# A change to a kernel

A Trainium2 kernel in Tile for eight cores. Each change is traced through the code before it is run; then its result is given, and at the end why.

## The inputs

From the reference program:

~~~python
kernel_name = 'mk_flamingo_gated_d1_seqx_r4_356c52'
~~~

The reference program's inputs, by name, type and shape, before any split over the cores:

~~~text
x: bfloat16 [32, 128, 512]
ctx_2048: bfloat16 [32, 128, 512]
g_xattn: bfloat16 [1]
g_ffn: bfloat16 [1]
L0_xattn_q_w: bfloat16 [512, 512]
L0_xattn_q_b: bfloat16 [512]
L0_xattn_k_w: bfloat16 [512, 512]
L0_xattn_k_b: bfloat16 [512]
L0_xattn_v_w: bfloat16 [512, 512]
L0_xattn_v_b: bfloat16 [512]
L0_xattn_k_img_w: bfloat16 [512, 512]
L0_xattn_k_img_b: bfloat16 [512]
L0_xattn_v_img_w: bfloat16 [512, 512]
L0_xattn_v_img_b: bfloat16 [512]
L0_xattn_o_w: bfloat16 [512, 512]
L0_xattn_o_b: bfloat16 [512]
L0_xattn_norm_q_w: bfloat16 [512]
L0_xattn_norm_k_w: bfloat16 [512]
L0_xattn_norm_k_img_w: bfloat16 [512]
L0_ffn_W_fc: bfloat16 [2048, 512]
L0_ffn_W_proj: bfloat16 [512, 2048]
~~~

## The kernel

This version passes the check below.

~~~python
import numpy as np
import concourse.tile as tile
from concourse import mybir
from concourse.masks import make_identity
F32 = mybir.dt.float32
BF16 = mybir.dt.bfloat16
ALU = mybir.AluOpType
ACTF = mybir.ActivationFunctionType
AX = mybir.AxisListType
ALL = ("core_a", "core_b", "hbm")
P = 128
NB = 4
D = 512
HID = 2048
ET_ = mybir.EngineType
SCALE = 1.0 / float(np.sqrt(32.0))
def input_shard_spec():
    return {
        "x": (ALL, None, None),
        "ctx_2048": (ALL, None, None),
        "L0_ffn_W_fc": (ALL, None),
        "L0_ffn_W_proj": (None, ALL),
    }
def kernel(tc, ins, outs):
    nc = tc.nc
    out = outs[0]
    x, ctx = ins["x"], ins["ctx_2048"]
    with (
        tc.sbuf_pool(name="const", bufs=1) as cp,
        tc.sbuf_pool(name="work", bufs=2) as wp,
        tc.psum_pool(name="ps", bufs=1) as pp,
        tc.manual_schedule(engines={ET_.PE, ET_.DVE, ET_.Activation, ET_.Pool}),
    ):
        def hp_tile(shape, name):
            return pp.tile(shape, F32, name=name, tag="hp", bufs=2)
        def u_tile(shape, name):
            return pp.tile(shape, F32, name=name, tag="u", bufs=1)
        def s_tile(shape, name):
            return pp.tile(shape, F32, name=name, tag="s", bufs=4)
        def tp_tile(shape, name, dt=BF16):
            return pp.tile(shape, dt, name=name, tag="tp", bufs=1)
        ctx2 = ctx.rearrange("b t d -> (b t) d")
        xv = x.rearrange("b t d -> t b d")
        ctxT = [cp.tile([P, 4, 256], BF16, name=f"ctxT{h}") for h in range(2)]
        wT = {nm: cp.tile([P, 4, 512], BF16, name="wT_" + nm) for nm in ("k_img_w", "v_img_w", "q_w", "o_w")}
        x_sb = [cp.tile([P, 2, D], BF16, name=f"x_sb{h}") for h in range(2)]
        wf = cp.tile([P, 2, 8, 64], BF16, name="wf")
        wpj = cp.tile([P, 4, 4, 64], BF16, name="wpj")
        wname = {"k": "k_img_w", "q": "q_w", "v": "v_img_w", "o": "o_w"}
        def load_wT(k):
            nc.sync.dma_start_transpose(out=wT[wname[k]][:], in_=ins["L0_xattn_" + wname[k]][:, :])
        vb_bc = cp.tile([P, D], BF16, name="vb_bc")
        ob_bc = cp.tile([P, D], BF16, name="ob_bc")
        nc.sync.dma_start_transpose(out=ctxT[0][:], in_=ctx2[0:256, :])
        nc.scalar.dma_start(out=wf[:], in_=ins["L0_ffn_W_fc"].rearrange("(j p) (g e) -> p j g e", p=P, e=64))
        nc.scalar.preload_act_table_set("natural_log_exp_and_others")
        nc.scalar.dma_start(out=x_sb[0][:], in_=xv[:, 0:2, :])
        load_wT("k")
        load_wT("q")
        nc.sync.dma_start(out=wpj[:], in_=ins["L0_ffn_W_proj"].rearrange("(c p) (g e) -> p c g e", p=P, e=64))
        load_wT("v")
        nc.sync.dma_start(out=vb_bc[:], in_=ins["L0_xattn_v_img_b"][None, :].to_broadcast((P, D)))
        nc.sync.dma_start(out=x_sb[1][:], in_=xv[:, 2:4, :])
        nc.sync.dma_start_transpose(out=ctxT[1][:], in_=ctx2[256:512, :])
        load_wT("o")
        nc.sync.dma_start(out=ob_bc[:], in_=ins["L0_xattn_o_b"][None, :].to_broadcast((P, D)))
        vrow = [cp.tile([4, P], BF16, name="vrow0"), cp.tile([12, P], BF16, name="vrow1")]
        for t, k, nm in ((0, 0, "k_img_b"), (1, 2, "norm_k_img_w"), (1, 1, "norm_q_w"), (1, 0, "q_b")):
            nc.gpsimd.dma_start(out=vrow[t][4 * k : 4 * k + 4, :], in_=ins["L0_xattn_" + nm].rearrange("(c p) -> c p", p=P))
        ident = cp.tile([P, P], BF16, name="ident")
        make_identity(nc, ident[:])
        g_sb = cp.tile([P, 2], BF16, name="g_sb")
        nc.gpsimd.dma_start(out=g_sb[:, 0:1], in_=ins["g_xattn"][None, :].to_broadcast((P, 1)))
        nc.gpsimd.dma_start(out=g_sb[:, 1:2], in_=ins["g_ffn"][None, :].to_broadcast((P, 1)))
        warm = cp.tile([P, 512], BF16, name="warm")
        nc.vector.memset(warm[:], 0.0)
        ones = cp.tile([P, P], BF16, name="ones")
        nc.vector.memset(ones[:], 1.0)
        wps = s_tile([P, 512], "warm")
        for k in range(12):
            nc.tensor.matmul(wps[:], lhsT=warm[:, 0:P], rhs=warm[:], start=True, stop=True)
        inv32 = cp.tile([P, 1], F32, name="inv32")
        nc.vector.memset(inv32[:], 1.0 / 32.0)
        eps_ln = cp.tile([P, 1], F32, name="eps_ln")
        nc.vector.memset(eps_ln[:], 1e-5)
        eps_rms = cp.tile([P, 1], F32, name="eps_rms")
        nc.vector.memset(eps_rms[:], 1e-6)
        eps_ffn = cp.tile([P, 1], F32, name="eps_ffn")
        nc.vector.memset(eps_ffn[:], float(np.finfo(np.float32).eps))
        Ms = []
        for b in range(NB):
            m = cp.tile([P, 4, P], BF16, name=f"M{b}")
            nc.vector.memset(m[:], 0.0)
            Ms.append(m)
        kbias = cp.tile([P, 4], F32, name="kbias")
        kbw = cp.tile([P, 4], F32, name="kbw")
        vec = cp.tile([P, 12], F32, name="vec")
        wqk = cp.tile([P, 4], F32, name="wqk")
        tg = cp.tile([P, 2], F32, name="tg")
        obt = cp.tile([P, D], F32, name="obt")
        x1 = [cp.tile([P, D], F32, name=f"x1_{b}") for b in range(NB)]
        xnT = [cp.tile([P, 4, 256], BF16, name=f"xnT{h}") for h in range(2)]
        kT = [cp.tile([P, 4, 256], BF16, name=f"kT{h}") for h in range(2)]
        qT = [cp.tile([P, 4, 256], BF16, name=f"qT{h}") for h in range(2)]
        V = [cp.tile([P, D], BF16, name=f"V{b}") for b in range(NB)]
        xn2T = [cp.tile([P, 4, P], BF16, name=f"xn2T{b}") for b in range(NB)]
        o_sb = [cp.tile([P, D], BF16, name=f"o_sb{b}") for b in range(NB)]
        mine1 = cp.tile([P, 2, 4, P], BF16, name="mine1")
        mine2 = cp.tile([P, 2, 4, P], BF16, name="mine2")
        every1 = cp.tile([P, 8, 1024], BF16, name="every1")
        every2 = cp.tile([P, 8, 1024], BF16, name="every2")
        W1 = every1[:].rearrange("p r (j c h) -> p r j c h", j=2, c=4)
        W2 = every2[:].rearrange("p r (j d) -> p r j d", j=2)
        def vectors(t):
            n = 4 if t == 0 else 12
            vps = tp_tile([P, n], "vps")
            nc.tensor.transpose(vps[:], vrow[t][:], ident[:n, :n])
            nc.vector.tensor_copy(out=(kbias if t == 0 else vec)[:], in_=vps[:])
            if t == 1:
                nc.vector.scalar_tensor_tensor(out=wqk[:], in0=vec[:, 4:8], scalar=SCALE, in1=vec[:, 8:12], op0=ALU.mult, op1=ALU.mult)
                nc.vector.tensor_tensor(out=kbw[:], in0=wqk[:], in1=kbias[:], op=ALU.mult)
        def gates():
            nc.scalar.activation(out=tg[:], in_=g_sb[:], func=ACTF.Exp, scale=2.0)
            nc.vector.tensor_scalar(out=tg[:], in0=tg[:], scalar1=1.0, scalar2=None, op0=ALU.add)
            nc.vector.reciprocal(out=tg[:], in_=tg[:])
            nc.vector.tensor_scalar(out=tg[:], in0=tg[:], scalar1=-2.0, scalar2=1.0, op0=ALU.mult, op1=ALU.add)
            nc.vector.tensor_scalar(out=obt[:], in0=ob_bc[:], scalar1=tg[:, 0:1], scalar2=None, op0=ALU.mult)
        def residual(b):
            nc.gpsimd.tensor_tensor(out=x1[b][:], in0=x_sb[b // 2][:, b % 2, :], in1=obt[:], op=ALU.add)
        def rstd_of(dst, src, eps, scale=1.0):
            nc.scalar.activation(out=dst, in_=src, func=ACTF.Ln, bias=eps, scale=scale)
            nc.scalar.activation(out=dst, in_=dst, func=ACTF.Exp, scale=-0.5)
        def ln_stats(src):
            st = wp.tile([P, 6], F32, name="st", tag="st", bufs=4)
            nc.vector.bn_stats(out=st[:], in_=src)
            mv = wp.tile([P, 2], F32, name="mv", tag="mv", bufs=4)
            nc.vector.bn_aggr(out=mv[:], in_=st[:])
            return mv
        def ln_rstd(mv):
            rs = wp.tile([P, 1], F32, name="rs", tag="rs", bufs=4)
            rstd_of(rs[:], mv[:, 1:2], eps_ln[:])
            return mv, rs
        def ln_apply(src, mv, rs):
            xn = wp.tile([P, D], BF16, name="xn", tag="xn", bufs=2)
            nc.vector.tensor_scalar(out=xn[:], in0=src, scalar1=mv[:, 0:1], scalar2=rs[:], op0=ALU.subtract, op1=ALU.mult)
            return xn
        def transpose_to(dst, src, on_act):
            tp = tp_tile([P, 4, P], "tp")
            for dk in range(4):
                nc.tensor.transpose(tp[:, dk, :], src[:, dk * P : (dk + 1) * P], ident[:])
            if on_act:
                nc.scalar.activation(out=dst, in_=tp[:], func=ACTF.Copy)
            else:
                nc.vector.tensor_copy(out=dst, in_=tp[:])
        def proj_mm(w, src, o2, alloc, name):
            ps = alloc([P, 2, 256], name + "ps")
            for o1 in range(2):
                ob = 2 * o2 + o1
                for dk in range(4):
                    nc.tensor.matmul(ps[:, o1, :], lhsT=w[:, dk, ob * P : (ob + 1) * P], rhs=src[:, dk, :], start=dk == 0, stop=dk == 3)
            return ps
        def pair_tile(name):
            return wp.tile([P, 4, 256], BF16, name=name, tag=name, bufs=2 if name == "sq" else 1)
        def k_sq(ps, o2, sq):
            for o1 in range(2):
                ob = 2 * o2 + o1
                nc.scalar.activation(out=sq[:, ob, :], in_=ps[:, o1, :], func=ACTF.Square, bias=kbias[:, ob : ob + 1])
        def k_w(ps, o2, kw):
            for o1 in range(2):
                ob = 2 * o2 + o1
                nc.scalar.activation(out=kw[:, ob, :], in_=ps[:, o1, :], func=ACTF.Identity, bias=kbw[:, ob : ob + 1], scale=wqk[:, ob : ob + 1])
        def q_b(ps, o2, qb):
            for o1 in range(2):
                ob = 2 * o2 + o1
                nc.scalar.activation(out=qb[:, ob, :], in_=ps[:, o1, :], func=ACTF.Identity, bias=vec[:, ob : ob + 1])
        def square(pb):
            sq = pair_tile("sq")
            nc.vector.tensor_tensor(out=sq[:], in0=pb[:], in1=pb[:], op=ALU.mult)
            return sq
        def sumsq(sq, alloc):
            ssq = alloc([P, 256], "ssq", F32) if alloc is tp_tile else alloc([P, 256], "ssq")
            for ob in range(4):
                nc.tensor.matmul(ssq[:], lhsT=ones[:], rhs=sq[:, ob, :], start=ob == 0, stop=ob == 3)
            return ssq
        def rms(ssq):
            lnr = wp.tile([P, 256], F32, name="lnr", tag="lnr", bufs=2)
            nc.scalar.activation(out=lnr[:], in_=ssq[:], func=ACTF.Ln, bias=eps_rms[:], scale=1.0 / D)
            r = wp.tile([P, 256], BF16, name="r", tag="r", bufs=2)
            nc.scalar.activation(out=r[:], in_=lnr[:], func=ACTF.Exp, scale=-0.5)
            return r
        def scaled(dst, pb, r):
            nc.vector.tensor_tensor(out=dst[:], in0=pb[:], in1=r[:].unsqueeze(1).to_broadcast((P, 4, 256)), op=ALU.mult)
        def v_proj(b, alloc):
            h, t = b // 2, b % 2
            ps = alloc([P, 512], "vps")
            for dk in range(4):
                nc.tensor.matmul(ps[:], lhsT=ctxT[h][:, dk, t * P : (t + 1) * P], rhs=wT["v_img_w"][:, dk, :], start=dk == 0, stop=dk == 3)
            return ps
        def v_out(b, ps):
            nc.vector.tensor_tensor(out=V[b][:], in0=ps[:], in1=vb_bc[:], op=ALU.add)
        def bc(t):
            return t[:].unsqueeze(2).to_broadcast((P, 16, 64))
        def tern_act(w, pfx, func):
            t = wp.tile([P, 16, 64], BF16, name=pfx, tag=pfx, bufs=1)
            nc.scalar.activation(out=t[:], in_=w[:].rearrange("p a g e -> p (a g) e"), func=func)
            return t
        def tern_scale(w, pfx):
            w3 = w[:].rearrange("p a g e -> p (a g) e")
            asum = wp.tile([P, 16], F32, name=pfx + "as", tag=pfx + "as", bufs=1)
            nc.vector.tensor_reduce(out=asum[:], in_=w3, axis=AX.X, op=ALU.add, apply_absolute_value=True)
            sc = wp.tile([P, 16], BF16, name=pfx + "s", tag=pfx + "s", bufs=1)
            nc.vector.tensor_scalar(out=sc[:], in0=asum[:], scalar1=1.0 / 64.0, scalar2=1e-8, op0=ALU.mult, op1=ALU.max)
            th = wp.tile([P, 16], F32, name=pfx + "th", tag=pfx + "th", bufs=1)
            nc.vector.tensor_scalar(out=th[:], in0=sc[:], scalar1=0.501953125, scalar2=None, op0=ALU.mult)
            return sc, th
        def tern_mask(ab, th):
            nc.vector.tensor_tensor(out=ab[:], in0=ab[:], in1=bc(th), op=ALU.is_gt)
        def tern_signed(sg, sc):
            nc.gpsimd.tensor_tensor(out=sg[:], in0=sg[:], in1=bc(sc), op=ALU.mult)
        def tern_value(ab, sg, eng):
            eng.tensor_tensor(out=ab[:], in0=ab[:], in1=sg[:], op=ALU.mult)
        def mine_of(q, mine, proj, j):
            qv = q[:].rearrange("p (j g) e -> p j (g e)", j=4 if proj else 2)
            tp = tp_tile([P, 4, P], "tpw")
            for c in range(4):
                src = qv[:, c, j * P : (j + 1) * P] if proj else qv[:, j, c * P : (c + 1) * P]
                nc.tensor.transpose(tp[:, c, :], src, ident[:])
            nc.scalar.activation(out=mine[:, j], in_=tp[:], func=ACTF.Copy)
        def scores(b):
            h, tok = b // 2, slice((b % 2) * P, (b % 2 + 1) * P)
            sts = [s_tile([P, 4, P], "S") for _ in range(4)]
            for ob in range(4):
                for i in range(4):
                    r = slice(32 * i, 32 * i + 32)
                    nc.tensor.matmul(sts[i][:, ob, :], lhsT=qT[h][r, ob, tok], rhs=kT[h][r, ob, tok], start=True, stop=True, tile_position=(32 * i, 0))
            return sts
        def maxes(b, sts):
            for i in range(4):
                nc.vector.tensor_reduce(out=Ms[b][:, :, 32 * i : 32 * i + 1], in_=sts[i][:], axis=AX.X, op=ALU.max, negate=True)
        def neg_max(b):
            tp = tp_tile([P, 4, P], "tpm")
            for ob in range(4):
                nc.tensor.transpose(tp[:, ob, :], Ms[b][:, ob, :], ident[:])
            negm = wp.tile([P, 4, P], BF16, name="negm", tag="negm", bufs=2)
            nc.vector.tensor_copy(out=negm[:], in_=tp[:])
            return negm
        def probs(b, negm):
            h, tok = b // 2, slice((b % 2) * P, (b % 2 + 1) * P)
            E = wp.tile([P, 4, 4, P], BF16, name="E", tag="E", bufs=2)
            sts = [s_tile([P, 4, P], "ST") for _ in range(4)]
            for i in range(4):
                nc.tensor.matmul(sts[i][:], lhsT=ones[32 * i : 32 * i + 1, :], rhs=negm[32 * i : 32 * i + 1, :, :], start=True, stop=False, tile_position=(32 * i, 0), skip_group_check=True)
            for ob in range(4):
                for i in range(4):
                    r = slice(32 * i, 32 * i + 32)
                    nc.tensor.matmul(sts[i][:, ob, :], lhsT=kT[h][r, ob, tok], rhs=qT[h][r, ob, tok], start=False, stop=True, tile_position=(32 * i, 0), skip_group_check=True)
            for i in range(4):
                nc.scalar.activation(out=E[:, i], in_=sts[i][:], func=ACTF.Exp)
            return E
        def weighted(b, E):
            L = tp_tile([P, 4, P], "L", F32)
            UT = u_tile([P, 4, P], "UT")
            for i in range(4):
                r = slice(32 * i, 32 * i + 32)
                nc.tensor.matmul(L[r, :, :], lhsT=ones[:, 0:32], rhs=E[:, i], start=True, stop=True, tile_position=(0, 32 * i))
            for ob in range(4):
                for i in range(4):
                    r = slice(32 * i, 32 * i + 32)
                    hd = ob * 4 + i
                    nc.tensor.matmul(UT[r, ob, :], lhsT=V[b][:, 32 * hd : 32 * hd + 32], rhs=E[:, i, ob, :], start=True, stop=True, tile_position=(0, 32 * i))
            rL = wp.tile([P, 4, P], F32, name="rL", tag="rL", bufs=2)
            nc.scalar.activation(out=rL[:], in_=L[:], func=ACTF.Ln)
            nc.scalar.activation(out=rL[:], in_=rL[:], func=ACTF.Exp, scale=-1.0)
            return UT, rL
        def normalise(UT, rL):
            aT = wp.tile([P, 4, P], BF16, name="aT", tag="aT", bufs=2)
            nc.vector.tensor_tensor(out=aT[:], in0=UT[:], in1=rL[:], op=ALU.mult)
            return aT
        def o_proj(b, aT):
            op = u_tile([P, 512], "op")
            for ob in range(4):
                nc.tensor.matmul(op[:], lhsT=aT[:, ob, :], rhs=wT["o_w"][:, ob, :], start=ob == 0, stop=ob == 3)
            return op
        def o_res(b, op):
            nc.vector.scalar_tensor_tensor(out=x1[b][:], in0=op[:], scalar=tg[:, 0:1], in1=x1[b][:], op0=ALU.mult, op1=ALU.add)
        hs, h2s, r2s = {}, {}, {}
        def ffn_in(b, parts, eng):
            if b not in hs:
                hs[b] = wp.tile([P, 16, P], BF16, name="h", tag="h", bufs=3)
                h2s[b] = wp.tile([P, 16, P], BF16, name="h2", tag="h2", bufs=2)
            h, h2 = hs[b], h2s[b]
            for q in parts:
                hp = hp_tile([P, 4, P], "hp")
                for k in range(4):
                    kk = 4 * q + k
                    for dk in range(4):
                        nc.tensor.matmul(hp[:, k, :], lhsT=W1[:, kk // 2, kk % 2, dk, :], rhs=xn2T[b][:, dk, :], start=dk == 0, stop=dk == 3)
                hr = wp.tile([P, 4, P], BF16, name="hr", tag="hr", bufs=3)
                nc.scalar.activation(out=hr[:], in_=hp[:], func=ACTF.Relu)
                sl = slice(4 * q, 4 * q + 4)
                nc.vector.tensor_tensor(out=h[:, sl, :], in0=hr[:], in1=hr[:], op=ALU.mult)
                eng.tensor_tensor(out=h2[:, sl, :], in0=h[:, sl, :], in1=h[:, sl, :], op=ALU.mult)
        def ffn_rms(b):
            h2 = h2s[b]
            ssq = hp_tile([P, P], "fssq")
            for k in range(16):
                g = k % 4
                nc.tensor.matmul(ssq[32 * g : 32 * g + 32, :], lhsT=ones[:, 0:32], rhs=h2[:, k, :], start=k < 4, stop=k >= 12, tile_position=(0, 32 * g))
            ssb = wp.tile([P, P], F32, name="ssb", tag="ssb", bufs=2)
            nc.vector.tensor_copy(out=ssb[:], in_=ssq[:])
            return ssb
        def ffn_r2(b, ssb):
            sp = tp_tile([P, 1], "sp", F32)
            nc.tensor.matmul(sp[:], lhsT=ssb[:], rhs=inv32[:], start=True, stop=True)
            r = wp.tile([P, 1], F32, name="r2", tag="r2", bufs=4)
            rstd_of(r[:], sp[:], eps_ffn[:], scale=1.0 / HID)
            nc.vector.tensor_tensor(out=r[:], in0=r[:], in1=tg[:, 1:2], op=ALU.mult)
            r2s[b] = r
        def ffn_mm(b, y, lo, hi, ks):
            for kk in ks:
                nc.tensor.matmul(y[:], lhsT=hs[b][:, kk, :], rhs=W2[:, kk // 2, kk % 2, lo:hi], start=kk == 0, stop=kk == 15)
        def ffn_out(b, y, lo, hi):
            nc.vector.scalar_tensor_tensor(out=o_sb[b][:, lo:hi], in0=y[:], scalar=r2s[b][:], in1=x1[b][:, lo:hi], op0=ALU.mult, op1=ALU.add)
        wk, wq = wT["k_img_w"], wT["q_w"]
        ab1 = tern_act(wf, "ab1", ACTF.Abs)
        sc1, th1 = tern_scale(wf, "w1")
        mv = [ln_stats(x_sb[0][:, t, :]) for t in range(2)]
        ln = [ln_rstd(mv[t]) for t in range(2)]
        vectors(0)
        sg1 = tern_act(wf, "sg1", ACTF.Sign)
        xn = [ln_apply(x_sb[0][:, t, :], *ln[t]) for t in range(2)]
        kp = [proj_mm(wk, ctxT[0], 0, s_tile, "k"), proj_mm(wk, ctxT[0], 1, s_tile, "k")]
        ksq = pair_tile("sq")
        k_sq(kp[0], 0, ksq)
        k_sq(kp[1], 1, ksq)
        tern_signed(sg1, sc1)
        vectors(1)
        for t in range(2):
            transpose_to(xnT[0][:, :, t * P : (t + 1) * P], xn[t], False)
        kw = pair_tile("kw")
        k_w(kp[0], 0, kw)
        tern_mask(ab1, th1)
        qp = [proj_mm(wq, xnT[0], 0, s_tile, "q")]
        ssq = sumsq(ksq, tp_tile)
        qp.append(proj_mm(wq, xnT[0], 1, s_tile, "q"))
        kr = rms(ssq)
        qb = pair_tile("qb")
        q_b(qp[0], 0, qb)
        k_w(kp[1], 1, kw)
        q_b(qp[1], 1, qb)
        tern_value(ab1, sg1, nc.vector)
        scaled(kT[0], kw, kr)
        vp = v_proj(0, u_tile)
        qsq = square(qb)
        v_out(0, vp)
        kp = [proj_mm(wk, ctxT[1], 0, hp_tile, "k")]
        ssq = sumsq(qsq, tp_tile)
        qr = rms(ssq)
        mv = [ln_stats(x_sb[1][:, t, :]) for t in range(2)]
        ln = [ln_rstd(mv[t]) for t in range(2)]
        kp.append(proj_mm(wk, ctxT[1], 1, hp_tile, "k"))
        scaled(qT[0], qb, qr)
        ksq = pair_tile("sq")
        kw = pair_tile("kw")
        k_sq(kp[0], 0, ksq)
        k_sq(kp[1], 1, ksq)
        k_w(kp[0], 0, kw)
        k_w(kp[1], 1, kw)
        with tc.collective(replica_groups=[list(range(8))], shared_outs=[every1[:], every2[:]], sems=2) as cc:
            s1, s2 = cc.sems
            st = scores(0)
            maxes(0, st)
            for j in range(2):
                mine_of(ab1, mine1, False, j)
            cc.remote_dma_broadcast_einops(every1[:], mine1[:].rearrange("p j c h -> p (j c h)"), remote_sem=s1, repeat="R p f -> S p R f")
            vp = v_proj(1, u_tile)
            negm = neg_max(0)
            E = probs(0, negm)
            xn = [ln_apply(x_sb[1][:, t, :], *ln[t]) for t in range(2)]
            v_out(1, vp)
            ssq = sumsq(ksq, hp_tile)
            for t in range(2):
                transpose_to(xnT[1][:, :, t * P : (t + 1) * P], xn[t], False)
            ab2 = tern_act(wpj, "ab2", ACTF.Abs)
            sg2 = tern_act(wpj, "sg2", ACTF.Sign)
            st = scores(1)
            sc2, th2 = tern_scale(wpj, "w2")
            tern_signed(sg2, sc2)
            UT, rL = weighted(0, E)
            kr = rms(ssq)
            maxes(1, st)
            qp = [proj_mm(wq, xnT[1], 0, hp_tile, "q"), proj_mm(wq, xnT[1], 1, hp_tile, "q")]
            qb = pair_tile("qb")
            q_b(qp[0], 0, qb)
            q_b(qp[1], 1, qb)
            negm = neg_max(1)
            aT = normalise(UT, rL)
            E = probs(1, negm)
            o_mm = o_proj(0, aT)
            qsq = square(qb)
            gates()
            tern_mask(ab2, th2)
            residual(0)
            tern_value(ab2, sg2, nc.gpsimd)
            residual(1)
            o_res(0, o_mm)
            mv = ln_stats(x1[0][:])
            ssq = sumsq(qsq, hp_tile)
            qr = rms(ssq)
            ln = ln_rstd(mv)
            scaled(kT[1], kw, kr)
            scaled(qT[1], qb, qr)
            vp = v_proj(2, hp_tile)
            xn = ln_apply(x1[0][:], *ln)
            v_out(2, vp)
            st = scores(2)
            transpose_to(xn2T[0][:], xn, True)
            maxes(2, st)
            UT, rL = weighted(1, E)
            for j in range(2):
                mine_of(ab2, mine2, True, j)
            cc.remote_dma_broadcast_einops(every2[:], mine2[:].rearrange("p j c h -> p (j c h)"), remote_sem=s2, repeat="R p f -> S p R f")
            cc.wait_inc(s1, 16, acquire=[every1[:]])
            cc.wait_inc(s2, 16, acquire=[every2[:]])
        residual(2)
        residual(3)
        pieces = {(0, 0): (0, D), (1, 0): (0, D), (2, 0): (0, D), (3, 0): (0, 256), (3, 1): (256, 512)}
        rcv = {k: cp.tile([P, 8, hi - lo], BF16, name=f"rcv{k[0]}{k[1]}") for k, (lo, hi) in pieces.items()}
        outv = out.rearrange("(r b) t d -> t r b d", r=8)
        with tc.collective(replica_groups=[list(range(8))], shared_outs=[t[:] for t in rcv.values()], sems=len(pieces)) as cc:
            sem = dict(zip(pieces, cc.sems))
            def emit(b, c, y):
                lo, hi = pieces[b, c]
                ffn_out(b, y, lo, hi)
                cc.remote_dma_broadcast_einops(rcv[b, c][:], o_sb[b][:, lo:hi], remote_sem=sem[b, c], repeat="R p f -> S p R f")
            ffn_in(0, (0, 1), nc.gpsimd)
            negm = neg_max(2)
            aT = normalise(UT, rL)
            E = probs(2, negm)
            o_mm = o_proj(1, aT)
            o_res(1, o_mm)
            mv = ln_stats(x1[1][:])
            ffn_in(0, (2,), nc.gpsimd)
            ln = ln_rstd(mv)
            xn = ln_apply(x1[1][:], *ln)
            st = scores(3)
            vp = v_proj(3, u_tile)
            v_out(3, vp)
            maxes(3, st)
            UT, rL = weighted(2, E)
            ffn_in(0, (3,), nc.gpsimd)
            transpose_to(xn2T[1][:], xn, True)
            ffn_in(1, (0,), nc.gpsimd)
            negm = neg_max(3)
            aT = normalise(UT, rL)
            E = probs(3, negm)
            o_mm = o_proj(2, aT)
            o_res(2, o_mm)
            mv = ln_stats(x1[2][:])
            ffn_in(1, (1, 2), nc.gpsimd)
            ssb = ffn_rms(0)
            ln = ln_rstd(mv)
            xn = ln_apply(x1[2][:], *ln)
            UT, rL = weighted(3, E)
            ffn_in(1, (3,), nc.gpsimd)
            ffn_r2(0, ssb)
            transpose_to(xn2T[2][:], xn, True)
            aT = normalise(UT, rL)
            o_mm = o_proj(3, aT)
            o_res(3, o_mm)
            mv = ln_stats(x1[3][:])
            ffn_in(2, (0, 1), nc.gpsimd)
            ln = ln_rstd(mv)
            xn = ln_apply(x1[3][:], *ln)
            y = u_tile([P, 512], "y")
            ffn_mm(0, y, 0, D, range(0, 16))
            emit(0, 0, y)
            ssb = ffn_rms(1)
            transpose_to(xn2T[3][:], xn, True)
            ffn_in(2, (2, 3), nc.gpsimd)
            ffn_r2(1, ssb)
            y = s_tile([P, 512], "y")
            ffn_mm(1, y, 0, D, range(0, 16))
            emit(1, 0, y)
            ffn_in(3, (0, 1, 2, 3), nc.vector)
            ssb = ffn_rms(2)
            ffn_r2(2, ssb)
            y = s_tile([P, 512], "y")
            ffn_mm(2, y, 0, D, range(0, 16))
            emit(2, 0, y)
            ssb = ffn_rms(3)
            y = s_tile([P, 256], "y3")
            ffn_mm(3, y, 0, 256, range(0, 8))
            ffn_r2(3, ssb)
            ffn_mm(3, y, 0, 256, range(8, 16))
            emit(3, 0, y)
            y = s_tile([P, 256], "y3")
            ffn_mm(3, y, 256, 512, range(0, 16))
            emit(3, 1, y)
            for k in pieces:
                cc.wait_inc(sem[k], 16, acquire=[rcv[k][:]])
        for k, (lo, hi) in pieces.items():
            nc.sync.dma_start(out=outv[:, :, k[0], lo:hi], in_=rcv[k][:])
~~~

## The check

Each version is built for the chip and then run in the instruction-level simulator with its race detector on. The run must end, and the outputs must be finite and agree with the reference within bounds. A version can fail by a data race, a semaphore race, a deadlock, NaN or inf, wrong values, a read of memory that it has not written, or a refusal by the build. The simulator fills memory that was never written with NaN and refuses most reads of bytes that still belong to an earlier tile. Tile gives a tile its slot at its first write; tiles of one tag take their slots in the order in which the code first writes them, while other ready work may be reordered; a deadlock over slots is found when the kernel is built. The race detector takes semaphore waits and drains, with what follows from them, as order. Queue order serves between TensorE's matmuls and transposes, except in the row-tile case below; on another engine it does not order a compute instruction's write after an earlier compute instruction's read, whatever the distance. It also counts as data races, when nothing orders them, two engines on one PSUM bank and 32-partition quadrant, reads included; two matmuls from different row tiles of one tiling mode into one bank and quadrant; and two Pool instructions in which different Q7 cores both read or both write the same 16 partitions, the cores being counted from each operand's start partition. A wait on an engine's compute instruction covers its earlier compute instructions. Most reads of SBUF or PSUM bytes last written under another tensor's name are refused, padding included.

## Change 1, to the kernel above

~~~diff
--- before.py
+++ after.py
@@ -49,8 +49,7 @@
         wname = {"k": "k_img_w", "q": "q_w", "v": "v_img_w", "o": "o_w"}
         def load_wT(k):
             nc.sync.dma_start_transpose(out=wT[wname[k]][:], in_=ins["L0_xattn_" + wname[k]][:, :])
-        vb_bc = cp.tile([P, D], BF16, name="vb_bc")
-        ob_bc = cp.tile([P, D], BF16, name="ob_bc")
+        ob_row = cp.tile([1, D], BF16, name="ob_row")
         nc.sync.dma_start_transpose(out=ctxT[0][:], in_=ctx2[0:256, :])
         nc.scalar.dma_start(out=wf[:], in_=ins["L0_ffn_W_fc"].rearrange("(j p) (g e) -> p j g e", p=P, e=64))
         nc.scalar.preload_act_table_set("natural_log_exp_and_others")
@@ -59,13 +58,12 @@
         load_wT("q")
         nc.sync.dma_start(out=wpj[:], in_=ins["L0_ffn_W_proj"].rearrange("(c p) (g e) -> p c g e", p=P, e=64))
         load_wT("v")
-        nc.sync.dma_start(out=vb_bc[:], in_=ins["L0_xattn_v_img_b"][None, :].to_broadcast((P, D)))
         nc.sync.dma_start(out=x_sb[1][:], in_=xv[:, 2:4, :])
         nc.sync.dma_start_transpose(out=ctxT[1][:], in_=ctx2[256:512, :])
         load_wT("o")
-        nc.sync.dma_start(out=ob_bc[:], in_=ins["L0_xattn_o_b"][None, :].to_broadcast((P, D)))
-        vrow = [cp.tile([4, P], BF16, name="vrow0"), cp.tile([12, P], BF16, name="vrow1")]
-        for t, k, nm in ((0, 0, "k_img_b"), (1, 2, "norm_k_img_w"), (1, 1, "norm_q_w"), (1, 0, "q_b")):
+        nc.sync.dma_start(out=ob_row[:], in_=ins["L0_xattn_o_b"][None, :])
+        vrow = [cp.tile([4, P], BF16, name="vrow0"), cp.tile([16, P], BF16, name="vrow1")]
+        for t, k, nm in ((0, 0, "k_img_b"), (1, 2, "norm_k_img_w"), (1, 1, "norm_q_w"), (1, 0, "q_b"), (1, 3, "v_img_b")):
             nc.gpsimd.dma_start(out=vrow[t][4 * k : 4 * k + 4, :], in_=ins["L0_xattn_" + nm].rearrange("(c p) -> c p", p=P))
         ident = cp.tile([P, P], BF16, name="ident")
         make_identity(nc, ident[:])
@@ -95,6 +93,7 @@
         kbias = cp.tile([P, 4], F32, name="kbias")
         kbw = cp.tile([P, 4], F32, name="kbw")
         vec = cp.tile([P, 12], F32, name="vec")
+        vbT = cp.tile([P, 4], BF16, name="vbT")
         wqk = cp.tile([P, 4], F32, name="wqk")
         tg = cp.tile([P, 2], F32, name="tg")
         obt = cp.tile([P, D], F32, name="obt")
@@ -112,11 +111,14 @@
         W1 = every1[:].rearrange("p r (j c h) -> p r j c h", j=2, c=4)
         W2 = every2[:].rearrange("p r (j d) -> p r j d", j=2)
         def vectors(t):
-            n = 4 if t == 0 else 12
+            n = 4 if t == 0 else 16
             vps = tp_tile([P, n], "vps")
             nc.tensor.transpose(vps[:], vrow[t][:], ident[:n, :n])
-            nc.vector.tensor_copy(out=(kbias if t == 0 else vec)[:], in_=vps[:])
-            if t == 1:
+            if t == 0:
+                nc.vector.tensor_copy(out=kbias[:], in_=vps[:])
+            else:
+                nc.vector.tensor_copy(out=vec[:], in_=vps[:, 0:12])
+                nc.vector.tensor_copy(out=vbT[:], in_=vps[:, 12:16])
                 nc.vector.scalar_tensor_tensor(out=wqk[:], in0=vec[:, 4:8], scalar=SCALE, in1=vec[:, 8:12], op0=ALU.mult, op1=ALU.mult)
                 nc.vector.tensor_tensor(out=kbw[:], in0=wqk[:], in1=kbias[:], op=ALU.mult)
         def gates():
@@ -124,7 +126,12 @@
             nc.vector.tensor_scalar(out=tg[:], in0=tg[:], scalar1=1.0, scalar2=None, op0=ALU.add)
             nc.vector.reciprocal(out=tg[:], in_=tg[:])
             nc.vector.tensor_scalar(out=tg[:], in0=tg[:], scalar1=-2.0, scalar2=1.0, op0=ALU.mult, op1=ALU.add)
-            nc.vector.tensor_scalar(out=obt[:], in0=ob_bc[:], scalar1=tg[:, 0:1], scalar2=None, op0=ALU.mult)
+        def out_bias():
+            ps = hp_tile([P, 512], "ob")
+            nc.tensor.matmul(ps[:], lhsT=ones[0:1, :], rhs=ob_row[:], start=True, stop=False)
+            for ob in range(4):
+                nc.tensor.matmul(ps[:], lhsT=vbT[:, ob : ob + 1].to_broadcast((P, P)), rhs=wT["o_w"][:, ob, :], start=False, stop=ob == 3)
+            nc.scalar.activation(out=obt[:], in_=ps[:], func=ACTF.Copy, scale=tg[:, 0:1])
         def residual(b):
             nc.gpsimd.tensor_tensor(out=x1[b][:], in0=x_sb[b // 2][:, b % 2, :], in1=obt[:], op=ALU.add)
         def rstd_of(dst, src, eps, scale=1.0):
@@ -144,8 +151,8 @@
             xn = wp.tile([P, D], BF16, name="xn", tag="xn", bufs=2)
             nc.vector.tensor_scalar(out=xn[:], in0=src, scalar1=mv[:, 0:1], scalar2=rs[:], op0=ALU.subtract, op1=ALU.mult)
             return xn
-        def transpose_to(dst, src, on_act):
-            tp = tp_tile([P, 4, P], "tp")
+        def transpose_to(dst, src, on_act, tag="tp"):
+            tp = pp.tile([P, 4, P], BF16, name="tp", tag=tag, bufs={"tp": 1, "u": 1, "hp": 2}[tag])
             for dk in range(4):
                 nc.tensor.transpose(tp[:, dk, :], src[:, dk * P : (dk + 1) * P], ident[:])
             if on_act:
@@ -173,10 +180,9 @@
             for o1 in range(2):
                 ob = 2 * o2 + o1
                 nc.scalar.activation(out=qb[:, ob, :], in_=ps[:, o1, :], func=ACTF.Identity, bias=vec[:, ob : ob + 1])
-        def square(pb):
-            sq = pair_tile("sq")
-            nc.vector.tensor_tensor(out=sq[:], in0=pb[:], in1=pb[:], op=ALU.mult)
-            return sq
+        def square(pb, o2, sq):
+            sl = slice(2 * o2, 2 * o2 + 2)
+            nc.vector.tensor_tensor(out=sq[:, sl, :], in0=pb[:, sl, :], in1=pb[:, sl, :], op=ALU.mult)
         def sumsq(sq, alloc):
             ssq = alloc([P, 256], "ssq", F32) if alloc is tp_tile else alloc([P, 256], "ssq")
             for ob in range(4):
@@ -192,12 +198,12 @@
             nc.vector.tensor_tensor(out=dst[:], in0=pb[:], in1=r[:].unsqueeze(1).to_broadcast((P, 4, 256)), op=ALU.mult)
         def v_proj(b, alloc):
             h, t = b // 2, b % 2
-            ps = alloc([P, 512], "vps")
+            ps = tp_tile([P, 512], "vps", F32) if alloc is tp_tile else alloc([P, 512], "vps")
             for dk in range(4):
                 nc.tensor.matmul(ps[:], lhsT=ctxT[h][:, dk, t * P : (t + 1) * P], rhs=wT["v_img_w"][:, dk, :], start=dk == 0, stop=dk == 3)
             return ps
         def v_out(b, ps):
-            nc.vector.tensor_tensor(out=V[b][:], in0=ps[:], in1=vb_bc[:], op=ALU.add)
+            nc.scalar.activation(out=V[b][:], in_=ps[:], func=ACTF.Copy)
         def bc(t):
             return t[:].unsqueeze(2).to_broadcast((P, 16, 64))
         def tern_act(w, pfx, func):
@@ -219,18 +225,20 @@
             nc.gpsimd.tensor_tensor(out=sg[:], in0=sg[:], in1=bc(sc), op=ALU.mult)
         def tern_value(ab, sg, eng):
             eng.tensor_tensor(out=ab[:], in0=ab[:], in1=sg[:], op=ALU.mult)
-        def mine_of(q, mine, proj, j):
+        def mine_of(q, mine, proj, j, on_act):
             qv = q[:].rearrange("p (j g) e -> p j (g e)", j=4 if proj else 2)
             tp = tp_tile([P, 4, P], "tpw")
             for c in range(4):
                 src = qv[:, c, j * P : (j + 1) * P] if proj else qv[:, j, c * P : (c + 1) * P]
                 nc.tensor.transpose(tp[:, c, :], src, ident[:])
-            nc.scalar.activation(out=mine[:, j], in_=tp[:], func=ACTF.Copy)
+            if on_act:
+                nc.scalar.activation(out=mine[:, j], in_=tp[:], func=ACTF.Copy)
+            else:
+                nc.vector.tensor_copy(out=mine[:, j], in_=tp[:])
         def scores(b):
             h, tok = b // 2, slice((b % 2) * P, (b % 2 + 1) * P)
             sts = [s_tile([P, 4, P], "S") for _ in range(4)]
-            for ob in range(4):
-                for i in range(4):
+            for ob, i in [(ob, 2 * i2 + i1) for i2 in range(2) for ob in range(4) for i1 in range(2)]:
                     r = slice(32 * i, 32 * i + 32)
                     nc.tensor.matmul(sts[i][:, ob, :], lhsT=qT[h][r, ob, tok], rhs=kT[h][r, ob, tok], start=True, stop=True, tile_position=(32 * i, 0))
             return sts
@@ -327,103 +335,117 @@
         mv = [ln_stats(x_sb[0][:, t, :]) for t in range(2)]
         ln = [ln_rstd(mv[t]) for t in range(2)]
         vectors(0)
-        sg1 = tern_act(wf, "sg1", ACTF.Sign)
         xn = [ln_apply(x_sb[0][:, t, :], *ln[t]) for t in range(2)]
         kp = [proj_mm(wk, ctxT[0], 0, s_tile, "k"), proj_mm(wk, ctxT[0], 1, s_tile, "k")]
+        for t in range(2):
+            transpose_to(xnT[0][:, :, t * P : (t + 1) * P], xn[t], False, "u" if t else "tp")
         ksq = pair_tile("sq")
         k_sq(kp[0], 0, ksq)
         k_sq(kp[1], 1, ksq)
+        vectors(1)
+        sg1 = tern_act(wf, "sg1", ACTF.Sign)
         tern_signed(sg1, sc1)
-        vectors(1)
-        for t in range(2):
-            transpose_to(xnT[0][:, :, t * P : (t + 1) * P], xn[t], False)
-        kw = pair_tile("kw")
-        k_w(kp[0], 0, kw)
         tern_mask(ab1, th1)
         qp = [proj_mm(wq, xnT[0], 0, s_tile, "q")]
         ssq = sumsq(ksq, tp_tile)
         qp.append(proj_mm(wq, xnT[0], 1, s_tile, "q"))
         kr = rms(ssq)
-        qb = pair_tile("qb")
+        qb, qsq = pair_tile("qb"), pair_tile("sq")
         q_b(qp[0], 0, qb)
+        square(qb, 0, qsq)
+        q_b(qp[1], 1, qb)
+        square(qb, 1, qsq)
+        kw = pair_tile("kw")
+        k_w(kp[0], 0, kw)
+        tern_value(ab1, sg1, nc.gpsimd)
+        vp = v_proj(0, u_tile)
+        ssq = sumsq(qsq, tp_tile)
+        qr = rms(ssq)
         k_w(kp[1], 1, kw)
-        q_b(qp[1], 1, qb)
-        tern_value(ab1, sg1, nc.vector)
+        mv = [ln_stats(x_sb[1][:, t, :]) for t in range(2)]
+        gates()
+        scaled(qT[0], qb, qr)
         scaled(kT[0], kw, kr)
-        vp = v_proj(0, u_tile)
-        qsq = square(qb)
         v_out(0, vp)
         kp = [proj_mm(wk, ctxT[1], 0, hp_tile, "k")]
-        ssq = sumsq(qsq, tp_tile)
-        qr = rms(ssq)
-        mv = [ln_stats(x_sb[1][:, t, :]) for t in range(2)]
-        ln = [ln_rstd(mv[t]) for t in range(2)]
-        kp.append(proj_mm(wk, ctxT[1], 1, hp_tile, "k"))
-        scaled(qT[0], qb, qr)
-        ksq = pair_tile("sq")
-        kw = pair_tile("kw")
-        k_sq(kp[0], 0, ksq)
-        k_sq(kp[1], 1, ksq)
-        k_w(kp[0], 0, kw)
-        k_w(kp[1], 1, kw)
         with tc.collective(replica_groups=[list(range(8))], shared_outs=[every1[:], every2[:]], sems=2) as cc:
             s1, s2 = cc.sems
             st = scores(0)
+            kp.append(proj_mm(wk, ctxT[1], 1, hp_tile, "k"))
+            ksq, kw = pair_tile("sq"), pair_tile("kw")
+            k_sq(kp[0], 0, ksq)
+            k_w(kp[0], 0, kw)
+            k_sq(kp[1], 1, ksq)
+            k_w(kp[1], 1, kw)
+            mine_of(ab1, mine1, False, 0, False)
+            mine_of(ab1, mine1, False, 1, False)
             maxes(0, st)
-            for j in range(2):
-                mine_of(ab1, mine1, False, j)
+            ln = [ln_rstd(mv[t]) for t in range(2)]
             cc.remote_dma_broadcast_einops(every1[:], mine1[:].rearrange("p j c h -> p (j c h)"), remote_sem=s1, repeat="R p f -> S p R f")
-            vp = v_proj(1, u_tile)
+            cc.wait_inc(s1, 16, acquire=[every1[:]])
             negm = neg_max(0)
             E = probs(0, negm)
             xn = [ln_apply(x_sb[1][:, t, :], *ln[t]) for t in range(2)]
+            ssq = sumsq(ksq, u_tile)
+            for t in range(2):
+                transpose_to(xnT[1][:, :, t * P : (t + 1) * P], xn[t], False, "hp")
+            kr = rms(ssq)
+            vp = v_proj(1, tp_tile)
             v_out(1, vp)
-            ssq = sumsq(ksq, hp_tile)
-            for t in range(2):
-                transpose_to(xnT[1][:, :, t * P : (t + 1) * P], xn[t], False)
+            qp = [proj_mm(wq, xnT[1], 0, hp_tile, "q")]
+            st = scores(1)
+            qp.append(proj_mm(wq, xnT[1], 1, hp_tile, "q"))
+            maxes(1, st)
+            UT, rL = weighted(0, E)
+            qb, qsq = pair_tile("qb"), pair_tile("sq")
+            q_b(qp[0], 0, qb)
+            q_b(qp[1], 1, qb)
+            out_bias()
+            negm = neg_max(1)
+            aT = normalise(UT, rL)
+            square(qb, 0, qsq)
+            square(qb, 1, qsq)
+            E = probs(1, negm)
+            o_mm = o_proj(0, aT)
+            residual(0)
+            ssq = sumsq(qsq, hp_tile)
+            qr = rms(ssq)
+            scaled(kT[1], kw, kr)
+            o_res(0, o_mm)
+            scaled(qT[1], qb, qr)
+            st = scores(2)
+            mv = ln_stats(x1[0][:])
+            ln = ln_rstd(mv)
+            vp = v_proj(2, hp_tile)
+            v_out(2, vp)
+            UT, rL = weighted(1, E)
+            xn = ln_apply(x1[0][:], *ln)
+            residual(1)
             ab2 = tern_act(wpj, "ab2", ACTF.Abs)
             sg2 = tern_act(wpj, "sg2", ACTF.Sign)
-            st = scores(1)
+            maxes(2, st)
+            transpose_to(xn2T[0][:], xn, True)
             sc2, th2 = tern_scale(wpj, "w2")
             tern_signed(sg2, sc2)
-            UT, rL = weighted(0, E)
-            kr = rms(ssq)
-            maxes(1, st)
-            qp = [proj_mm(wq, xnT[1], 0, hp_tile, "q"), proj_mm(wq, xnT[1], 1, hp_tile, "q")]
-            qb = pair_tile("qb")
-            q_b(qp[0], 0, qb)
-            q_b(qp[1], 1, qb)
-            negm = neg_max(1)
+            tern_mask(ab2, th2)
+            tern_value(ab2, sg2, nc.gpsimd)
+            residual(2)
+            residual(3)
+            ffn_in(0, (0,), nc.gpsimd)
+            negm = neg_max(2)
             aT = normalise(UT, rL)
-            E = probs(1, negm)
-            o_mm = o_proj(0, aT)
-            qsq = square(qb)
-            gates()
-            tern_mask(ab2, th2)
-            residual(0)
-            tern_value(ab2, sg2, nc.gpsimd)
-            residual(1)
-            o_res(0, o_mm)
-            mv = ln_stats(x1[0][:])
-            ssq = sumsq(qsq, hp_tile)
-            qr = rms(ssq)
+            E = probs(2, negm)
+            o_mm = o_proj(1, aT)
+            o_res(1, o_mm)
+            mv = ln_stats(x1[1][:])
+            ffn_in(0, (1, 2), nc.gpsimd)
             ln = ln_rstd(mv)
-            scaled(kT[1], kw, kr)
-            scaled(qT[1], qb, qr)
-            vp = v_proj(2, hp_tile)
-            xn = ln_apply(x1[0][:], *ln)
-            v_out(2, vp)
-            st = scores(2)
-            transpose_to(xn2T[0][:], xn, True)
-            maxes(2, st)
-            UT, rL = weighted(1, E)
+            xn = ln_apply(x1[1][:], *ln)
+            st = scores(3)
             for j in range(2):
-                mine_of(ab2, mine2, True, j)
+                mine_of(ab2, mine2, True, j, True)
             cc.remote_dma_broadcast_einops(every2[:], mine2[:].rearrange("p j c h -> p (j c h)"), remote_sem=s2, repeat="R p f -> S p R f")
-            cc.wait_inc(s1, 16, acquire=[every1[:]])
             cc.wait_inc(s2, 16, acquire=[every2[:]])
-        residual(2)
-        residual(3)
         pieces = {(0, 0): (0, D), (1, 0): (0, D), (2, 0): (0, D), (3, 0): (0, 256), (3, 1): (256, 512)}
         rcv = {k: cp.tile([P, 8, hi - lo], BF16, name=f"rcv{k[0]}{k[1]}") for k, (lo, hi) in pieces.items()}
         outv = out.rearrange("(r b) t d -> t r b d", r=8)
@@ -433,17 +455,6 @@
                 lo, hi = pieces[b, c]
                 ffn_out(b, y, lo, hi)
                 cc.remote_dma_broadcast_einops(rcv[b, c][:], o_sb[b][:, lo:hi], remote_sem=sem[b, c], repeat="R p f -> S p R f")
-            ffn_in(0, (0, 1), nc.gpsimd)
-            negm = neg_max(2)
-            aT = normalise(UT, rL)
-            E = probs(2, negm)
-            o_mm = o_proj(1, aT)
-            o_res(1, o_mm)
-            mv = ln_stats(x1[1][:])
-            ffn_in(0, (2,), nc.gpsimd)
-            ln = ln_rstd(mv)
-            xn = ln_apply(x1[1][:], *ln)
-            st = scores(3)
             vp = v_proj(3, u_tile)
             v_out(3, vp)
             maxes(3, st)
~~~

### Trace

1. The hunks, in order.
- `vb_bc` and `ob_bc` go; `ob_row` [1,512] comes, `vrow1` grows to 16 rows with `v_img_b` in rows 12:16, and `vbT` [P,4] BF16 is new.
- `vectors(1)` transposes 16 rows and copies columns 0:12 and 12:16.
- `gates` loses the `obt` line; `out_bias` builds `obt` through an hp bank.
- `transpose_to` gets a tag (tp, u or hp); `square` works by halves; `v_proj` may use tp; `v_out` becomes a ScalarE Copy.
- `mine_of` gets `on_act`; `scores` issues row tiles 0,1 first, then 2,3.
- The main sequence is reordered: `wait_inc(s1...)` moves up, and `ffn_in(0,...)`, `scores(3)` and the block-1 output projection move into the first collective.

2. Value algebra. V no longer holds the bias. Softmax rows sum to one, so the bias adds vb to every attention row, and after projection adds vb·Wo. `out_bias` sums `ones[0:1,:]`×`ob_row` (the o bias on every row) with four matmuls of `vbT[:, ob]` broadcast over 128 columns against `wT["o_w"][:, ob, :]`. `vbT[p, c]` is vb[128c+p]. `aT` row 32i+e of block ob is feature 128·ob+32i+e, since `hd = ob * 4 + i`. The layouts agree. The scale `tg[:, 0:1]` matches the one in `o_res`, and `residual` adds x. The result is the same formula.

3. Legality of `out_bias`. The output is 512 fp32, one bank. The first matmul has K=1, `start=True`; the others have K=128, `start=False`, all on 128 output partitions, so the bits cleared once stay valid. Could K=1 and K=128 count as two row tiles of one tiling mode? Both start at row 0, and a 32-row tile and a full-array matmul are different modes. The stationary step of 0 lies inside the column-step range −1023 to 1024 that the Trainium skill gives for fast weight load. ScalarE reads PSUM and takes a [P,1] pointer scale.

4. First writes. `vrow1` rows 0:16 come from four DMAs of four rows, so all 16 rows are written before the transpose. `ident[:16,:16]` fits. The transposed tile is 16 BF16 wide, an even unit-step run, so each element lands at its own place. `vbT` is written in `vectors(1)`, before `out_bias`. `ob_row` has its DMA. `tg` is written by `gates`, now ahead of the collective; its input `g_sb` has both columns loaded. `obt` is written before `residual(0)`.

5. Tag s, four banks: warm, kp0, kp1, qp0 fill them, qp1 takes warm's bank, whose last accessor is an earlier TensorE matmul. `scores(0)` needs kp0, kp1, qp0, qp1 released. Their last readers, `k_w(kp[0])`, `k_w(kp[1])` and both `q_b`, precede it in code. The new loop lists (ob,i) = (0,0),(0,1),(1,0)...(3,1),(0,2)...(3,3): 16 pairs, each once, first writes in order sts[0] to sts[3]. Each row tile keeps its own bank. `probs(0)` waits for `maxes(0)`; `scores(1)` for the Exps of `probs(0)`; `scores(2)` for those of `probs(1)`; `scores(3)` for those of `probs(2)`. No reader sits behind its waiter.

6. Tag tp, one bank: vps0, tp (t=0), vps1, k ssq, q ssq, mine 0, mine 1, negm 0, vp(1), L(0), negm 1, L(1), xn2T[0], negm 2, mine2 twice. Is any release behind a blocked engine? The q sumsq on TensorE needs `rms(ssq)` for k; ScalarE reaches it after `k_sq` and `sg1`, which need only earlier results. Mine 0 needs qr's Ln and Pool's `tern_value`; Pool then has only `tern_signed` and `tern_value` ahead, the latter fed by `tern_mask`. `maxes(0)` follows the two mine copies on VectorE, and TensorE issued both before `neg_max(0)`. vp(1) is released by `v_out(1)`, which ScalarE runs after `rms(kr)`; that ssq is issued before `v_proj(1)`. L(0) is released by Ln ahead of `q_b`. The chain is acyclic.

7. Tag u, one bank: tp (t=1), vp0, k ssq, UT0, op0, UT1, op1. UT0 needs the Ln of the k ssq, earlier on ScalarE than the Ln of `weighted(0)`. op0 needs `normalise`, which needs rL only; `o_proj(0)` follows `probs(1)` on TensorE, and `probs(1)` needs `neg_max(1)`, ahead of `normalise` on VectorE. UT1 needs `o_res(0)`, which precedes it; op1 needs the second `normalise`. In the second collective vp(3) needs `o_res(1)`, already issued.

8. Tag hp, two banks: kp'0, kp'1, tp, tp, q0, q1, ob, ssq, vp2, then hp tiles. The third needs `k_w(kp[0])` and the fourth `k_w(kp[1])`, both on ScalarE before `probs(0)`'s Exps. `out_bias` needs `q_b(qp[0])`; ssq needs `q_b(qp[1])`. vp2 needs the obt activation. All come earlier in code.

9. SBUF rotations. `kw` and `qb` have one slot. The second `kw` follows `scaled(kT[0], kw, kr)`, and the second `qb` follows `scaled(qT[0], qb, qr)`. `sq` has two: the third tile waits on the first sumsq, the fourth on the second. `r` has two, with first readers already past. `E` has two: E(2) needs `weighted(0)`. Names: `weighted(1, E)` is called before `probs(2)` rebinds E; `weighted(2, E)` comes after; `transpose_to(xn2T[1]...)` still sees block 1's xn; `scaled(kT[1], kw, kr)` sees the second pair.

10. The moved wait. `ffn_in(0, (0,))` reads W1, a view of `every1`, inside the first collective. `cc.wait_inc(s1, 16, acquire=[every1[:]])` stands in front of it, and only the first broadcast raises s1; the second uses s2. Could cores wait on each other? Each issues its `mine1` broadcast before its wait, and `mine1` depends on no remote data. The `mine2` broadcast depends on every1 arriving, which still needs only the first sends. How the helper orders readers inside the block is not printed; the acquire list names the very bytes read.

11. Engine changes. `v_out` on ScalarE and `mine_of` on VectorE each read a whole tile whose writer is TensorE, with Tile's semaphores between. GpSimd's `tern_value` has SBUF operands from partition 0, so each core works on the same 16 partitions as in `tern_signed`. `residual(1)` precedes `o_res(1)`; `residual(2)` and `residual(3)` precede theirs. Every removed `ffn_in(0)`, `neg_max(2)` and `scores(3)` call reappears once, with parts 0, then 1 and 2, then 3.

12. Weighing: slot orders close, the algebra holds and all new bytes have writers. The riskiest new access is the read of `every1` inside the first collective, closed by `wait_inc(s1, 16, acquire=[every1[:]])`; next is the zero-step stationary operand. The forecast is a pass.

Verdict before the run: it passes the check (chance of passing: 77 in 100).

### Result

The version passed the check.

## Why change 1 passed

A near version failed with a data race:

~~~text
concourse.bass_interp.WorkerRaceCondition: Worker process crashed during simulation: 1 (exit code 1), 2 (exit code 1), 3 (exit code 1), 4 (exit code 1), 6 (exit code 1), 7 (exit code 1), 8 (exit code 1)
Worker 1 raised bass_rust.RaceCondition: Multi-core race on every1_207: prior op issued by core 0, current op issued by core 0 (detected on core 0)
READ(every1_207) without proper synchronization with prior op WRITE(every1_207) that updates collective_0_88 to 10, but this READ only waited on collective_0_88 >= 0.
[cut]
~~~

From that version to this one:

~~~diff
--- before.py
+++ after.py
@@ -383,4 +383,5 @@
             ln = [ln_rstd(mv[t]) for t in range(2)]
             cc.remote_dma_broadcast_einops(every1[:], mine1[:].rearrange("p j c h -> p (j c h)"), remote_sem=s1, repeat="R p f -> S p R f")
+            cc.wait_inc(s1, 16, acquire=[every1[:]])
             negm = neg_max(0)
             E = probs(0, negm)
@@ -445,5 +446,4 @@
                 mine_of(ab2, mine2, True, j, True)
             cc.remote_dma_broadcast_einops(every2[:], mine2[:].rearrange("p j c h -> p (j c h)"), remote_sem=s2, repeat="R p f -> S p R f")
-            cc.wait_inc(s1, 16, acquire=[every1[:]])
             cc.wait_inc(s2, 16, acquire=[every2[:]])
         pieces = {(0, 0): (0, D), (1, 0): (0, D), (2, 0): (0, D), (3, 0): (0, 256), (3, 1): (256, 512)}
~~~

The easiest place to break was `ffn_in(0, (0,), nc.gpsimd)`, which change 1 moves into the first collective. Its matmuls read `W1`, a view of `every1`, while the first broadcast's pushes, this core's own included, may still be landing in those bytes.

`cc.wait_inc(s1, 16, acquire=[every1[:]])`, now directly after the first broadcast, keeps it right. The settled rule for eight cores: a call of this form only declares the count, and this core's later accesses of the acquired buffer wait for it. Each of eight senders adds 2, giving 16. Standing in front of `ffn_in(0, (0,))`, it makes every `W1` matmul wait for 16 on s1.

The near version differs only in that line's place: there it stood after the `every2` broadcast, behind `ffn_in(0, (0,))` and `ffn_in(0, (1, 2))`. Those reads got no wait, and the message says so: a READ of `every1_207` "only waited on collective_0_88 >= 0" against a WRITE "that updates collective_0_88 to 10". The reader is likely a matmul of `ffn_in(0, (0,))`; the message does not name the instruction.

In the kernel before the change, the late place was safe because the first `ffn_in` stood in the second collective, after it. Since the call holds no engine, the early place does not stall `neg_max(0)` or the work behind it.

The trace in hindsight. Step 10 decided it: it named the new `every1` read and the line before it. The printed calls bear out the three PSUM slot lists of steps 6, 7 and 8.

Step 7, "op0, UT1, op1": `st = scores(2)` and the rest use other tags, so the u list itself stands, and "vp(3) needs `o_res(1)`" holds.

Step 6, "negm 1, L(1), xn2T[0], negm 2, mine2 twice": recounted, that order matches the code.

Step 8, "Tag hp, two banks: kp'0, kp'1, tp, tp, q0, q1, ob, ssq, vp2": it also matches, and no step's conclusion is false. One detail of step 7 is loose: "needs rL only" leaves out UT, which `normalise` also reads; the UT matmuls are issued earlier, so the slot order is unchanged.

Step 10 left the helper's reader ordering as not printed; the near run shows reads before the call go unordered and the pass shows later ones ordered. The zero-step stationary operand passed build and simulator; on a chip, not run.

To carry over. When a reader of a collective's shared buffer is moved earlier, check that the `wait_inc` naming that buffer in `acquire=` stands before the reader in code, since only later accesses wait for the count.
